# A change to a kernel

A Trainium2 kernel in raw Bass. Each change is traced through the code before it is run; then its result is given, and at the end why.

## The inputs

From the reference program:

~~~python
kernel_name = 'mk_conv_attn_hybrid_d2_conv_nchw96_f8f633'
~~~

The reference program's inputs, by name, type and shape:

~~~text
x: float32 [8, 96, 64, 64]
L0_conv_ln1_g: float32 [96]
L0_conv_ln1_b: float32 [96]
L0_conv_skip_scale: float32 [96]
L0_conv_ln2_g: float32 [96]
L0_conv_ln2_b: float32 [96]
L0_conv_skip_scale2: float32 [96]
L0_conv_in_proj_w: float32 [384, 96]
L0_conv_conv2d_w: float32 [192, 1, 3, 3]
L0_conv_conv2d_b: float32 [192]
L0_conv_x_proj_w: float32 [4, 38, 192]
L0_conv_dt_projs_w: float32 [4, 192, 6]
L0_conv_dt_projs_b: float32 [4, 192]
L0_conv_A_logs: float32 [768, 16]
L0_conv_Ds: float32 [768]
L0_conv_out_norm_g: float32 [192]
L0_conv_out_norm_b: float32 [192]
L0_conv_out_proj_w: float32 [96, 192]
L0_conv_cab_w1: float32 [32, 96, 3, 3]
L0_conv_cab_b1: float32 [32]
L0_conv_cab_w2: float32 [96, 32, 3, 3]
L0_conv_cab_b2: float32 [96]
L0_conv_ca_w1: float32 [3, 96, 1, 1]
L0_conv_ca_b1: float32 [3]
L0_conv_ca_w2: float32 [96, 3, 1, 1]
L0_conv_ca_b2: float32 [96]
L1_attn_Wqkv: float32 [96, 288]
L1_attn_bqkv: float32 [288]
L1_attn_Wff: float32 [96, 96]
L1_attn_bff: float32 [96]
L1_ffn_W1: float32 [384, 96]
L1_ffn_b1: float32 [384]
L1_ffn_W2: float32 [96, 384]
L1_ffn_b2: float32 [96]
~~~

## The kernel

This version passes the check below. Parts that the changes do not touch are left out, as marked.

~~~python
import concourse.bass as bass
import numpy as np
from concourse import mybir
from contextlib import ExitStack
F32 = mybir.dt.float32
BF16 = mybir.dt.bfloat16
F16 = mybir.dt.float16
F8 = mybir.dt.float8e5
ALU = mybir.AluOpType
ACT = mybir.ActivationFunctionType
AX_X = mybir.AxisListType.X
NB, C, H, W = 8, 96, 64, 64
L = H * W
DI = 2 * C
DA = 128
DR = DI - DA
NS = 16
RANK = 6
XR3 = 3 * (RANK + 2 * NS)
NDIR = 4
# ... lines 21 to 27 left out
CH = 512
NCH = L // CH
RPC = CH // W
SC = 1024
NSC = L // SC
PAD = W + 2
CRR = 16
CRC = CRR * W
CONVR = H // CRR
SLOTS = 2
# ... lines 38 to 44 left out
def column_map():
    at, cols = 0, {}
    for name, shape in (
        ("conv_b", (2,)), ("conv_wr", (9,)), ("dt_b", (6,)), ("ln1", (2,)), ("on", (2, 2)),
        ("w_out", (2, C)), ("skip", (1,)), ("ln2", (2,)), ("cab1_b", (1,)), ("cab2_b", (1,)), ("skip2", (1,)), ("ca1", (SQ3,)), ("ca1_b", (1,)),
# ... lines 50 to 63 stand in the diff
def setup_columns():
    at, cols = 0, {}
    for name, shape in (("conv_w", (9,)), ("a_log", (6, NS)), ("ds", (2, NDIR)), ("dt_w", (8, 128)), ("sel", (2, NS)), ("w1_t", (HID,)), ("w2_t", (MT, C))):
        cols[name] = (at, shape)
        at += int(np.prod(shape))
    return cols, at
def build(nc, x, weights, phase_weights, setup_weights, out, gate_dram, gn_dram):
    cols, n_cols = column_map()
    pcols, n_pcols = phase_columns()
    post_col = pcols["cab1"][0]
    scols, n_scols = setup_columns()
    place = [(nc.sbuf_base + 31) // 32 * 32]
    def put(name, shape, dt):
        size = int(np.prod(shape[1:])) * (4 if dt == F32 else 2 if dt in (BF16, F16) else 1)
        t = nc.alloc_sbuf_tensor_at(name, shape, dt, offset=place[0])
        place[0] += (size + 31) // 32 * 32
        return t
    wt = put("wt", [128, n_cols], F32)
    conv_diag = put("conv_diag", [128, 9, 128], F32)
    sel = put("sel", [XR3, 3, NS, 128], BF16)
    dt_w = put("dt_w", [XR3, 3, 8, 128], BF16)
# ... lines 85 to 94 left out
    def at(name, shape, dt, offset):
        return nc.alloc_sbuf_tensor_at(name, shape, dt, offset=base + offset)
    KB16 = L * 4
    B0 = 6 * KB16
    PADB = (PAD * PAD * 4 + 31) // 32 * 32
    B1, B2, C0 = B0 + PADB, B0 + 2 * PADB, B0 + 3 * PADB
    def big(name, slot, parts=128):
        return at(name, [parts, L], F32, slot)
    def col(name, p=128, i=None):
        first, shape = cols[name]
        ap = wt[0:p, first:first + int(np.prod(shape))]
        if len(shape) == 2:
            ap = ap.rearrange("p (a b) -> p a b", a=shape[0])
        if len(shape) == 3:
            ap = ap.rearrange("p (a b c) -> p a b c", a=shape[0], b=shape[1])
        return ap if i is None else ap[:, i:i + 1]
    def phase_col(t, name, p=128):
        first, shape = pcols[name]
        first -= post_col if first >= post_col else 0
        ap = t[0:p, first:first + int(np.prod(shape))]
        if len(shape) == 2:
            ap = ap.rearrange("p (a b) -> p a b", a=shape[0])
        if len(shape) == 3:
            ap = ap.rearrange("p (a b c) -> p a b c", a=shape[0], b=shape[1])
        return ap
    def scol(t, name, p=128):
        first, shape = scols[name]
        ap = t[0:p, first:first + int(np.prod(shape))]
        return ap.rearrange("p (a b) -> p a b", a=shape[0]) if len(shape) == 2 else ap
    x_nat = big("x_nat", 0, C)
    x_tok = at("x_tok", [128, GROUPS, C], F32, KB16)
    gn_t = big("gn_t", 2 * KB16, C)
    cen1 = big("cen1", 3 * KB16, C)
    sq1 = big("sq1", 0, C)
    rs1 = big("rs1", 5 * KB16, C)
    pad = [at(f"pad{i}", [128, PAD, PAD], F32, o) for i, o in enumerate((B0, B1))]
    gate_a = big("gate_a", B2)
    gate_r = big("gate_r", 4 * KB16, DR)
    gn_small = at("gn_small", [C, 64], F32, C0)
    prep_w = at("prep_w", [128, post_col], F32, C0 + 512)
    ua = big("ua", 0)
    ur = big("ur", KB16)
    parts = at("parts", [XR3, NDIR, L], BF16, 2 * KB16)
    conv_acc = big("conv_acc", 5 * KB16)
    hi = at("hi", [XR3, L], BF16, 4 * KB16)
    mid = at("mid", [XR3, L], BF16, 4 * KB16 + KB16 // 2)
    rest = big("rest", 5 * KB16, XR3)
    ya = big("ya", 4 * KB16)
    yr = big("yr", 5 * KB16)
    KB4 = SC * 4
    scan_place = iter(range(B0, B0 + 64 * KB4, KB4))
# ... lines 146 to 150 left out
    yrc = big("yrc", 0, DR)
    sqa = big("sqa", KB16)
    sqr = big("sqr", 2 * KB16, DR)
    rs = big("rs", 3 * KB16)
    gate_a2 = big("gate_a2", B0)
    gate_r2 = big("gate_r2", B1, DR)
    gn_2 = big("gn_2", B2, C)
    x1 = big("x1", KB16, C)
# ... lines 159 to 167 stand in the diff
    x2 = x1
    cen3 = big("cen3", 3 * KB16, C)
    sq3 = big("sq3", 0, C)
    rs3 = big("rs3", 5 * KB16, C)
    tn = big("tn", 4 * KB16, C + 1)
    kv = at("kv", [128, GROUPS, 2 * C], F32, B0)
# ... lines 174 to 176 left out
    x3 = big("x3", 2 * KB16, C)
    KB1 = CH * 2
    h16 = at("h16", [128, 2, MT, CH], F16, B0)
    h16b = at("h16b", [128, 2, MT, CH], F16, B0 + 6 * KB1)
    h8 = at("h8", [128, 2, MT, CH], F8, B0 + 12 * KB1)
    y16 = at("y16", [C, 2, CH], F16, B0 + 15 * KB1)
    y16b = at("y16b", [C, 2, CH], F16, B0 + 17 * KB1)
    q1 = at("q1", [C, 2, CH], F8, B0 + 19 * KB1)
    setup = at("setup", [128, n_scols], F32, 0)
    dt_r = at("dt_r", [XR3, 8, 128], F32, KB16)
    with ExitStack() as ctx:
        ps2 = [ctx.enter_context(nc.psum_tensor(f"ps{i}", [128, SC], F32)) for i in range(4)]
        ps = [[t[:, s * CH:(s + 1) * CH] for s in range(SLOTS)] for t in ps2]
        names = """w_loaded prep_w_in post_w_in setup_act setup_dve setup_pool
        x_nat_in x_tok_in gn_stats gn_dve mean_mm gn_mm gn_act scales_ready x_turned gn_scaled gn_ready gn_out
        ln1_mean_mm ln1_centered ln1_squared ln1_var_mm ln1_log ln1_rsqrt ln1_unit ln1_ready pads_zero
        xi_mm xi_out xr_mm xr_out za_mm za_out zr_mm zr_out gn_stored gates_ready gates_stored
        conv_mm u_ready conv_r ur_ready xp_mm xp_hi xp_rest xp_mid xp_ready
        scan_init pre_mm dt_abs dt_exp dt_ln dt_relu dt_back dt_low dt_log delta_ready du_ready
# ... lines 196 to 202 stand in the diff
        t2_mean_mm t2_centered t2_squared t2_var_mm t2_log t2_rsqrt q1_ready h_mm h_half h_biased h_quant
        y_mm y_half y_biased y_ready stored""".split()
        S = {n: ctx.enter_context(nc.semaphore(n)) for n in names}
        xv = x.rearrange("b c h w -> b c (h w)")
        xt = x.rearrange("b c h w -> b (c h w)").rearrange("b (g p c) -> (b g) p c", p=128, c=C)
        ov = out.rearrange("b c h w -> b c (h w)")
        with nc.Block() as block:
# ... lines 210 to 219 left out
            def _(dve):
                dve.wait_ge(S["w_loaded"], 32)
                for t in range(9):
                    nc.vector.tensor_scalar(conv_diag[:, t, :], col("ident"), scol(setup, "conv_w")[:, t:t + 1],
                                            None, ALU.mult)
                for i, half, lo, hi_ in ((0, 0, 0, 128), (1, 1, 0, 128), (2, 0, 0, 64), (2, 1, 64, 128)):
                    nc.vector.tensor_copy(sel[:, i, :, lo:hi_], scol(setup, "sel", XR3)[:, half, :].unsqueeze(2)
                                          .broadcast_to([XR3, NS, hi_ - lo]))
                src = scol(setup, "dt_w", XR3)
                nc.vector.tensor_copy(dt_w[:, 0, :, :], src).then_inc(S["setup_dve"], 1)
                dve.wait_ge(S["setup_dve"], 1)
                nc.vector.tensor_tensor(dt_r[:, :, :], src, dt_w[:, 0, :, :], ALU.subtract).then_inc(S["setup_dve"], 1)
# ... lines 232 to 235 left out
                nc.vector.tensor_reduce(d_sum[:, :], scol(setup, "ds"), AX_X, ALU.add)
# ... lines 237 to 244 left out
                nc.vector.tensor_scalar(a_neg[:, :, :], a_neg[:, :, :], -1.0, None, ALU.mult)
# ... lines 246 to 248 left out
        def sl(j):
            return slice(j * CH, (j + 1) * CH) if isinstance(j, int) else bass.ds(j * CH, CH)
        def rows(j, by=0):
            return slice(j * RPC + by, j * RPC + by + RPC) if isinstance(j, int) else bass.ds(j * RPC + by, RPC)
        def rc(ap):
            return ap.rearrange("p (r w) -> p r w", w=W)
        def staggered(*stages):
            for t in range(NCH + max(lag for lag, _ in stages)):
                for lag, stage in sorted(stages, key=lambda s: -s[0]):
                    if 0 <= t - lag < NCH:
                        stage(t - lag)
        def wait_free(eng, freed, j, slots=1):
            if j >= slots:
                eng.wait_ge(freed, j - slots + 1)
        def ln_sum(pe, j, src, ready, bank, freed, done):
            pe.wait_ge(ready, j + 1)
            wait_free(pe, freed, j)
            pe.matmul(bank[0:C, :], col("ones_c", C), src[0:C, sl(j)], start=True, stop=True).then_inc(done, 1)
        def ln_center(dve, j, src, bank, mean_mm, cen, centered):
            dve.wait_ge(mean_mm, j + 1)
            dve.tensor_tensor(cen[:, sl(j)], src[0:C, sl(j)], bank[0:C, :], ALU.subtract).then_inc(centered, 1)
# ... lines 270 to 272 left out
        def ln_root(act, j, bank, var_mm, root, logged, done, p=C):
            act.wait_ge(var_mm, j + 1)
            act.activation(root[:, sl(j)], bank[0:p, :], ACT.Ln, bias=col("eps", p)).then_inc(logged, 1)
            act.wait_ge(logged, j + 1)
            act.activation(root[:, sl(j)], root[:, sl(j)], ACT.Exp, scale=-0.5).then_inc(done, 1)
        def ln_unit(dve, j, cen, root, rooted, unit, done):
            dve.wait_ge(rooted, j + 1)
            dve.tensor_tensor(unit[0:C, sl(j)], cen[:, sl(j)], root[:, sl(j)], ALU.mult).then_inc(done, 1)
        def prep_a(img, b):
            bank = dict(zip(("turn0", "turn1", "mean", "za", "var", "zr", "xi", "xr"), sum(ps, [])))
            with nc.Block() as block:
                @block.sync
                def _(sp):
                    sp.dma_start(x_nat[:, :], img(xv)).then_inc(S["x_nat_in"], 16)
                    sp.dma_start(prep_w[:, :], phase_weights[:, 0:post_col]).then_inc(S["prep_w_in"], 16)
                    with sp.Fori(0, GROUPS) as g:
                        sp.dma_start(x_tok[:, bass.ds(g, 1), :].rearrange("p a c -> p (a c)"), xt[bass.ds(b * GROUPS + g, 1)].rearrange("a p c -> (a p) c"))\
                          .then_inc(S["x_tok_in"], 16)
                    sp.wait_ge(S["gn_ready"], NCH)
# ... lines 292 to 297 left out
                def _(act):
                    ln_exp_tables(act)
                    act.wait_ge(S["gn_mm"], 1)
                    act.activation(gn_small[:, 0:32], bank["xr"][0:C, 32:64], ACT.Ln,
                                   bias=col("eps", C)).then_inc(S["gn_act"], 1)
# ... lines 303 to 309 left out
                    def z_out(j):
                        act.wait_ge(S["za_mm"], j + 1)
                        act.copy(gate_a[:, sl(j)], bank["za"]).then_inc(S["za_out"], 1)
                        act.wait_ge(S["zr_mm"], j + 1)
                        act.copy(gate_r[:, sl(j)], bank["zr"][0:DR, :]).then_inc(S["zr_out"], 1)
# ... lines 315 to 319 left out
                def _(dve):
# ... lines 321 to 323 left out
                    dve.wait_ge(S["gn_stats"], NCH)
# ... lines 325 to 330 left out
                    dve.scalar_tensor_tensor(rs1[:, 67:68], rs1[:, 66:67], rs1[:, 66:67], rs1[:, 65:66],
                                             ALU.mult, ALU.add).then_inc(S["gn_dve"], 1)
# ... lines 333 to 336 left out
                    dve.scalar_tensor_tensor(gn_small[:, 32:64], bank["xr"][0:C, 0:32], -1.0, gn_small[:, 0:32],
                                             ALU.mult, ALU.mult).then_inc(S["scales_ready"], 1)
# ... lines 339 to 349 left out
                    def x_out(j):
# ... lines 351 to 353 left out
                        dve.tensor_copy(pad[0][:, rows(j, 1), 1:W + 1], rc(bank["xi"])).then_inc(S["xi_out"], 1)
                        dve.wait_ge(S["xr_mm"], j + 1)
                        dve.tensor_copy(pad[1][:, rows(j, 1), 1:W + 1], rc(bank["xr"])).then_inc(S["xr_out"], 1)
                    staggered((0, normalise),
# ... lines 358 to 362 left out
                def _(pe):
# ... lines 364 to 373 left out
                    w_in = phase_col(prep_w, "w_in", C)
                    def turn(j):
                        wait_free(pe, S["gn_scaled"], j, 2)
                        for q in range(4):
                            mm = pe.transpose(bank[f"turn{j % 2}"][0:C, q * 128:(q + 1) * 128], x_tok[:, 4 * j + q, :],
                                              col("ident"))
                        mm.then_inc(S["x_turned"], 1)
                    def in_proj(j):
                        pe.wait_ge(S["ln1_ready"], j + 1)
                        for name, lo, hi_ in (("xi", 0, 128), ("xr", 128, 256), ("za", 256, 384), ("zr", 384, 512)):
                            wait_free(pe, S[name + "_out"], j)
                            pe.matmul(bank[name], w_in[:, lo:hi_], cen1[:, sl(j)], start=True, stop=True)\
                              .then_inc(S[name + "_mm"], 1)
                    staggered((0, turn),
# ... lines 388 to 392 left out
        def prep_b():
            with nc.Block() as block:
                @block.sync
                def _(sp):
                    sp.wait_ge(S["gates_ready"], NCH)
# ... lines 398 to 402 left out
                def _(pe):
                    with pe.Fori(0, NCH // SLOTS) as pair_of:
                        for s in range(SLOTS):
                            j = pair_of * SLOTS + s
                            pe.wait_ge(S["u_ready"], j + 1)
                            for t in range(9):
                                mm = pe.matmul(ps[0][s], conv_diag[:, t, :],
                                               pad[0][:, rows(j, t // 3), t % 3:t % 3 + W],
                                               start=(t == 0), stop=(t == 8))
                            mm.then_inc(S["conv_mm"], 1)
                    pe.wait_ge(S["u_ready"], NCH + SLOTS)
                    pe.wait_ge(S["ur_ready"], CONVR)
                    for k in range(NDIR):
                        with pe.Fori(0, NCH // SLOTS) as pair_of:
                            for s in range(SLOTS):
                                j = pair_of * SLOTS + s
                                by_col = ua[:, :].rearrange("p (h w) -> p w h", w=W)[:, rows(j), :]
                                pe.wait_ge(S["xp_rest"], k * NCH + j + 1)
                                o = ps[2][s][0:XR3, :]
                                pe.matmul(o, phase_col(prep_w, "w_x3")[:, k, 0, :], ua[:, sl(j)], start=True, stop=False)
                                pe.matmul(rc(o), phase_col(prep_w, "w_x3")[:, k, 1, :], by_col, start=False, stop=False)
                                pe.matmul(o, phase_col(prep_w, "w_x3")[:, k, 2, :], ur[:, sl(j)],
                                          start=False, stop=True).then_inc(S["xp_mm"], 1)
                @block.scalar
                def _(act):
                    act.sem_inc(S["u_ready"], SLOTS)
                    with act.Fori(0, NCH // SLOTS) as pair_of:
                        for s in range(SLOTS):
                            j = pair_of * SLOTS + s
                            act.wait_ge(S["conv_mm"], j + 1)
                            act.activation(ua[:, sl(j)], ps[0][s], ACT.Silu, bias=col("conv_b", 128, 0))\
                               .then_inc(S["u_ready"], 1)
# ... lines 435 to 446 stand in the diff
                    for k in range(NDIR):
                        with act.Fori(0, NCH // SLOTS) as pair_of:
                            for s in range(SLOTS):
# ... lines 450 to 460 stand in the diff
                        acc = rc(conv_acc[:, bass.ds(j * CRC, CRC)])
                        for t in range(9):
                            tap = pad[1][:, bass.ds(j * CRR + t // 3, CRR), t % 3:t % 3 + W]
                            weight = col("conv_wr")[:, t:t + 1]
                            if t == 0:
                                dve.tensor_scalar(acc, tap, weight, None, ALU.mult).then_inc(S["conv_r"], 1)
                            else:
                                dve.wait_ge(S["conv_r"], 9 * j + t)
                                dve.scalar_tensor_tensor(acc, tap, weight, acc, ALU.mult, ALU.add)\
                                   .then_inc(S["conv_r"], 1)
                    dve.sem_inc(S["xp_rest"], SLOTS)
                    for k in range(NDIR):
                        with dve.Fori(0, NCH // SLOTS) as pair_of:
# ... lines 474 to 488 stand in the diff
                if isinstance(c, int):
                    return c if T < 3 else NSC - 1 - c
                return eng.snap(c if T < 3 else c * -1 + (NSC - 1))
            def span(first, n):
                return slice(first, first + n) if isinstance(first, int) else bass.ds(first, n)
            def chunk(t, T, at):
                if T % 3 == 1:
                    return t[:, :].rearrange("p (h w) -> p w h", w=W)[:, span(at * (SC // H), SC // H), :]
                return t[:, span(at * SC, SC)]
            def like(t, T):
                return t.rearrange("p (w h) -> p w h", h=H) if T % 3 == 1 else t
            def part_cols(at, k, q):
                return parts[:, k, span(at * SC + q * CH, CH)]
            def each_chunk(body, eng):
                for T in range(6):
                    body(T, 0, (T - 1, NSC - 1) if T > 0 else None, (T, 1))
                    with eng.Fori(1, NSC - 1) as c:
                        body(T, c, (T, c - 1), (T, c + 1))
                    body(T, NSC - 1, (T, NSC - 2), (T + 1, 0) if T < 5 else None)
            with nc.Block() as block:
                @block.tensor
                def _(pe):
                    pe.sem_inc(S["summed"], CREDIT)
                    def spread(T, at, bank, kind, n):
                        for q in range(2):
                            mm = pe.matmul(bank[:, q * CH:(q + 1) * CH], sel[:, T % 3, n, :],
                                           part_cols(at, 2 * (T // 3) + kind, q), start=True, stop=True)
                        return mm
                    def pre_dt(T, at):
                        ways = [(2 * (T // 3) + T % 3,) * 2] if T % 3 < 2 else \
                            [(2 * (T // 3) + h, 4 + 2 * (T // 3) + h) for h in range(2)]
                        for q in range(2):
                            for i, (k, w) in enumerate(ways):
                                for p in range(3):
                                    mm = pe.matmul(pc[:, q * CH:(q + 1) * CH], dt_w[:, p, w, :],
                                                   part_cols(at, k, q), start=(i == 0 and p == 0),
                                                   stop=(i == len(ways) - 1 and p == 2))
                        mm.then_inc(S["pre_mm"], 1)
                    def add_up(g, n):
# ... lines 528 to 530 left out
                        for q in range(2):
                            mm = pe.matmul(py[:, q * CH:(q + 1) * CH], col("ident"),
                                           state[:, n % RING, q * CH:(q + 1) * CH],
                                           start=(n == 0), stop=(n == NS - 1))
                        mm.then_inc(S["summed"], 1)
# ... lines 536 to 558 left out
                def _(act):
# ... lines 560 to 562 left out
                    def softplus_1(T, g):
                        bias = col("dt_b", 128, T)
                        act.wait_ge(S["pre_mm"], g + 1)
                        act.wait_ge(S["dt_low"], g + CREDIT)
                        act.activation(zexp[:, :], pc[:, :], ACT.Abs, bias=bias).then_inc(S["dt_abs"], 1)
                        act.wait_ge(S["delta_ready"], g + CREDIT)
                        act.activation(relu_v[:, :], pc[:, :], ACT.Relu, bias=bias).then_inc(S["dt_relu"], 1)
# ... lines 570 to 572 left out
                    def softplus_3(g):
                        act.wait_ge(S["dt_exp"], g + 1)
                        act.activation(log_z[:, :], zexp[:, :], ACT.Ln, bias=col("one")).then_inc(S["dt_ln"], 1)
                    def steps(T, c, previous, following):
                        g = c + T * NSC
                        for n in range(NS):
# ... lines 579 to 585 left out
                            act.copy(c_sb[:, n % CRING, :], pc[:, :]).then_inc(S["c_copied"], 1)
# ... lines 587 to 598 left out
                def _(dve):
# ... lines 600 to 603 left out
                    def carry_on(T, g, n):
                        last = SC - 1 if T < 3 else 0
# ... lines 606 to 622 left out
                    def take_y(T, at, g):
# ... lines 624 to 630 left out
                        else:
                            dve.tensor_tensor(y, y, like(py[:, :], T), ALU.add).then_inc(S["y_taken"], 1)
                    def steps(T, c, previous, following):
# ... lines 634 to 642 left out
                        for n in range(NS):
# ... lines 644 to 656 left out
                            dve.tensor_tensor_scan(state[:, n % RING, way], decay[:, n % 2, way], dbu[:, n % 2, way],
                                                   carry[:, n:n + 1], ALU.mult, ALU.add).then_inc(S["scanned"], 1)
# ... lines 659 to 670 left out
                def _(pool):
# ... lines 672 to 678 left out
                    def log_3(g):
                        pool.wait_ge(S["dt_low"], g + 1 + CREDIT)
                        pool.wait_ge(S["dt_ln"], g + 1)
                        pool.tensor_tensor(log_z[:, :], log_z[:, :], zback[:, :], ALU.add)\
                            .then_inc(S["dt_log"], 1)
                    def steps(T, c, previous, following):
                        g = c + T * NSC
                        for n in range(NS):
                            pool.wait_ge(S["carried"], g * NS + n + 1 + CREDIT)
                            pool.wait_ge(S["c_copied"], g * NS + n + 1 + CREDIT)
                            pool.tensor_tensor(state[:, n % RING, :], state[:, n % RING, :], c_sb[:, n % CRING, :],
                                               ALU.mult).then_inc(S["weighted"], 1)
# ... lines 691 to 697 left out
        def post_a(img):
            bank = dict(zip(("yr", "on_mean", "on_var", "out", "ln2_mean", "ln2_var", "cab1_0", "cab1_1"),
                            sum(ps, [])))
            with nc.Block() as block:
                @block.sync
                def _(sp):
# ... lines 704 to 706 left out
                    sp.dma_start(post_w[:, :], phase_weights[:, post_col:n_pcols]).then_inc(S["post_w_in"], 16)
                    sp.wait_ge(S["x1_ready"], NCH)
                    sp.dma_start(x_nat2[:, :], img(xv)).then_inc(S["x_back"], 16)
                @block.tensor
                def _(pe):
                    first = cols["ident"][0] + DR
                    hi_ = wt[:, first:first + 128]
                    def fold(j):
                        turned = yr[:, :].rearrange("p (w h) -> p h w", h=H)[:, rows(j), :]
                        wait_free(pe, S["yr_copied"], j)
                        pe.matmul(bank["yr"], col("ident"), yr[:, sl(j)], start=True, stop=False)
                        pe.matmul(rc(bank["yr"]), hi_, turned, start=False, stop=True).then_inc(S["yr_mm"], 1)
                    def sum_192(j, a, r, name, ready, freed, done):
# ... lines 720 to 722 left out
                        pe.matmul(bank[name], col("ones_di", DR), r[:, sl(j)],
                                  start=False, stop=True).then_inc(done, 1)
                    def out_proj(j):
                        pe.wait_ge(S["gated"], j + 1)
                        wait_free(pe, S["x1_ready"], j)
                        pe.matmul(bank["out"][0:C, :], col("w_out")[:, 0, :], ya[:, sl(j)], start=True, stop=False)
                        pe.matmul(bank["out"][0:C, :], col("w_out", DR)[:, 1, :], yrc[:, sl(j)],
                                  start=False, stop=True).then_inc(S["out_mm"], 1)
                    staggered((0, fold),
                              (1, lambda j: sum_192(j, ya, yrc, "on_mean", S["yr_copied"], S["on_centered"],
                                                    S["on_mean_mm"])),
                              (2, lambda j: sum_192(j, sqa, sqr, "on_var", S["on_squared"], S["on_log"],
                                                    S["on_var_mm"])),
                              (4, out_proj),
                              (5, lambda j: ln_sum(pe, j, x1, S["x1_ready"], bank["ln2_mean"], S["ln2_centered"],
                                                   S["ln2_mean_mm"])),
# ... lines 739 to 753 stand in the diff
                        for t in range(3):
# ... lines 755 to 761 stand in the diff
                    pe.wait_ge(S["ca1_out"], 1)
                    pe.matmul(ps[1][1][0:C, 0:1], col("ca2", SQ3), small[0:SQ3, 17:18], start=True, stop=True)\
                      .then_inc(S["ca2_mm"], 1)
                @block.scalar
                def _(act):
                    ln_exp_tables(act)
                    def yr_copy(j):
                        act.wait_ge(S["yr_mm"], j + 1)
                        act.copy(yrc[:, sl(j)], bank["yr"][0:DR, :]).then_inc(S["yr_copied"], 1)
# ... lines 771 to 774 left out
                    def on_affine(j):
                        act.wait_ge(S["on_unit"], j + 1)
                        act.activation(ya[:, sl(j)], ya[:, sl(j)], ACT.Identity, bias=col("on")[:, 0, 1:2],
                                       scale=col("on")[:, 0, 0:1])
                        act.activation(yrc[:, sl(j)], yrc[:, sl(j)], ACT.Identity, bias=col("on", DR)[:, 1, 1:2],
# ... lines 780 to 786 stand in the diff
                                                    S["on_rsqrt"], 128)),
                              (3, on_affine),
                              (5, lambda j: ln_square(act, j, cen2, S["ln2_centered"], sq2, S["ln2_squared"])),
                              (6, lambda j: ln_root(act, j, bank["ln2_var"], S["ln2_var_mm"], rs2, S["ln2_log"],
                                                    S["ln2_rsqrt"])),
# ... lines 792 to 810 stand in the diff
                    act.wait_ge(S["ca2_mm"], 1)
                    act.activation(small[0:C, 18:19], ps[1][1][0:C, 0:1], ACT.Sigmoid,
# ... lines 813 to 826 stand in the diff
                    def on_center(j):
                        dve.wait_ge(S["on_mean_mm"], j + 1)
                        dve.tensor_tensor(ya[:, sl(j)], ya[:, sl(j)], bank["on_mean"], ALU.subtract)
                        dve.tensor_tensor(yrc[:, sl(j)], yrc[:, sl(j)], bank["on_mean"][0:DR, :], ALU.subtract)\
                           .then_inc(S["on_centered"], 1)
                    def on_unit(j):
                        dve.wait_ge(S["on_rsqrt"], j + 1)
                        dve.tensor_tensor(ya[:, sl(j)], ya[:, sl(j)], rs[:, sl(j)], ALU.mult)
                        dve.tensor_tensor(yrc[:, sl(j)], yrc[:, sl(j)], rs[0:DR, sl(j)], ALU.mult)\
                           .then_inc(S["on_unit"], 1)
                    def gate(j):
# ... lines 838 to 840 left out
                        dve.tensor_tensor(ya[:, sl(j)], ya[:, sl(j)], gate_a2[:, sl(j)], ALU.mult)
                        dve.tensor_tensor(yrc[:, sl(j)], yrc[:, sl(j)], gate_r2[:, sl(j)], ALU.mult)\
                           .then_inc(S["gated"], 1)
                    def skip(j):
                        dve.wait_ge(S["out_mm"], j + 1)
                        dve.scalar_tensor_tensor(x1[:, sl(j)], gn_2[:, sl(j)], col("skip", C), bank["out"][0:C, :],
                                                 ALU.mult, ALU.add).then_inc(S["x1_ready"], 1)
                    staggered((1, on_center), (3, on_unit), (3, gate), (4, skip),
                              (5, lambda j: ln_center(dve, j, x1, bank["ln2_mean"], S["ln2_mean_mm"], cen2,
                                                      S["ln2_centered"])),
                              (7, lambda j: ln_unit(dve, j, cen2, rs2, S["ln2_rsqrt"], cen2, S["ln2_unit"])))
                    dve.wait_ge(S["x_back"], 16)
# ... lines 853 to 862 stand in the diff
        def post_b(img):
            bank = dict(zip(("t1_mean", "t1_var", "kv0", "kv1", "kvt", "m", "f"), sum(ps, [])))
            bank.update(zip(("attn", "t2_mean", "t2_var", "y", "h0", "h1", "h2"), sum(ps, [])))
            with nc.Block() as block:
                @block.sync
                def _(sp):
                    with sp.Fori(0, 4) as i:
                        sp.wait_ge(S["y_ready"], (i + 1) * 2)
                        sp.dma_start(img(ov)[:, bass.ds(i * 2 * CH, 2 * CH)], x3[:, bass.ds(i * 2 * CH, 2 * CH)])\
# ... lines 872 to 874 left out
                def _(pe):
                    def kv_proj(j):
                        pe.wait_ge(S["tn_ready"], j + 1)
                        for i in (2 * j, 2 * j + 1):
                            wait_free(pe, S["kv_copied"], i, 2)
                            for q in range(2):
                                t = 2 * i + q
                                mm = pe.matmul(bank[f"kv{i % 2}"][:, q * 2 * C:(q + 1) * 2 * C],
                                               tn[:, t * 128:(t + 1) * 128], col("w_kv", C + 1),
                                               start=True, stop=True)
                            mm.then_inc(S["kv_mm"], 1)
                    def kv_sum(j):
                        pe.wait_ge(S["kv_copied"], 2 * j + 2)
                        for t in range(4 * j, 4 * j + 4):
                            mm = pe.matmul(bank["kvt"][0:C, 0:C], kv[:, t, C:2 * C], kv[:, t, 0:C],
                                           start=(t == 0), stop=(t == GROUPS - 1))
                        if j == NCH - 1:
                            mm.then_inc(S["kvt_mm"], 1)
                    pe.wait_ge(S["tn_one"], 1)
                    staggered((0, lambda j: ln_sum(pe, j, x2, S["x2_ready"], bank["t1_mean"], S["t1_centered"],
# ... lines 895 to 915 left out
                    def back(j):
                        pe.wait_ge(S["h_quant"], j + 1)
                        wait_free(pe, S["y_half"], j)
                        for m in range(MT):
                            mm = pe.matmul(bank["y"][0:C, :], w2_q[:, m, :], h8[:, j % 2, m, :],
                                           start=(m == 0), stop=(m == MT - 1))
                        mm.then_inc(S["y_mm"], 1)
                    staggered((0, attend),
# ... lines 924 to 929 left out
                def _(act):
                    ln_exp_tables(act)
                    def kv_copy(j):
                        for i in (2 * j, 2 * j + 1):
                            act.wait_ge(S["kv_mm"], i + 1)
                            act.copy(kv[:, 2 * i:2 * i + 2, :],
                                     bank[f"kv{i % 2}"][:, 0:4 * C].rearrange("p (t c) -> p t c", t=2))\
                               .then_inc(S["kv_copied"], 1)
                    staggered((0, lambda j: ln_square(act, j, cen3, S["t1_centered"], sq3, S["t1_squared"])),
# ... lines 939 to 942 left out
                    act.copy(m_sb[:, :], bank["m"][0:C, 0:C]).then_inc(S["m_out"], 1)
                    def half(j):
                        if j >= 2:
                            act.wait_ge(S["h_biased"], j - 1)
                        for m in range(MT):
                            act.wait_ge(S["h_mm"], j * MT + m + 1)
                            act.copy(h16[:, j % 2, m, :], bank[f"h{m}"]).then_inc(S["h_half"], 1)
# ... lines 950 to 955 left out
                    def y_half(j):
# ... lines 957 to 959 left out
                        act.copy(y16[:, j % 2, :], bank["y"][0:C, :]).then_inc(S["y_half"], 1)
# ... lines 961 to 968 left out
                def _(dve):
                    def weigh(j):
                        if j == 0:
                            dve.wait_ge(S["ca_ready"], 1)
                            dve.wait_ge(S["x1_skipped"], NCH)
                        dve.scalar_tensor_tensor(x1[:, sl(j)], cb[:, sl(j)], small[0:C, 18:19], x1[:, sl(j)],
                                                 ALU.mult, ALU.add).then_inc(S["x2_ready"], 1)
# ... lines 976 to 995 left out
                    def bias_relu(j):
                        if j >= 2:
                            dve.wait_ge(S["h_quant"], j - 1)
                        for m in range(MT):
                            dve.wait_ge(S["h_half"], j * MT + m + 1)
                            last = dve.tensor_scalar(h16b[:, j % 2, m, :], h16[:, j % 2, m, :], b1_q[:, m:m + 1],
                                                     0.0, ALU.add, ALU.max)
                        last.then_inc(S["h_biased"], 1)
                    def finish(j):
                        dve.wait_ge(S["y_half"], j + 1)
                        dve.tensor_scalar(y16b[:, j % 2, :], y16[:, j % 2, :], b2_q[:, 0:1], None, ALU.add)\
                           .then_inc(S["y_biased"], 1)
                        dve.wait_ge(S["y_biased"], j + 1)
                        dve.tensor_tensor(x3[:, sl(j)], x3[:, sl(j)], y16b[:, j % 2, :], ALU.add)\
                           .then_inc(S["y_ready"], 1)
                    staggered((0, attended),
# ... lines 1012 to 1014 left out
        with nc.Fori(0, NB) as b:
            def img(ap):
                return ap[bass.ds(b, 1)].rearrange("a c l -> (a c) l")
# ... lines 1018 to 1027 left out
def pack(inputs):
# ... lines 1029 to 1035 left out
    def put(name, value, p0=0):
        t, (first, shape) = (wt, cols[name]) if name in cols else (wp, pcols[name]) if name in pcols else \
            (ws, scols[name])
        value = _np.asarray(value)
        t[p0:p0 + value.shape[0], first:first + int(_np.prod(shape))] = value.reshape(value.shape[0], -1)
    g = {k[len("L0_conv_"):] if k.startswith("L0_conv_") else k: _np.asarray(v) for k, v in inputs.items()}
    cat = _np.concatenate
    wi = g["in_proj_w"].T
    put("w_in", cat([wi[:, :DA], wi[:, DA:DI], wi[:, DA:DI], wi[:, DI:DI + DA], wi[:, DI + DA:], wi[:, DI + DA:]], 1))
    cw = g["conv2d_w"].reshape(DI, 9)
    rem2 = lambda a: cat([a[DA:DI], a[DA:DI]], 0)
    put("conv_w", cw[:DA])
    put("conv_wr", rem2(cw))
    put("conv_b", _np.stack([g["conv2d_b"][:DA], rem2(g["conv2d_b"])], 1))
    wx = _np.zeros((128, NDIR, 3, XR3), _np.float32)
    al = g["A_logs"].reshape(NDIR, DI, NS)
    db = g["dt_projs_b"]
    ds = g["Ds"].reshape(NDIR, DI)
    a6 = _np.zeros((128, 6, NS), _np.float32)
    b6 = _np.zeros((128, 6), _np.float32)
    d2 = _np.zeros((128, 2, NDIR), _np.float32)
    dtw = _np.zeros((XR3, 8, 128), _np.float32)
    for k in range(NDIR):
        half = slice(DR * (k % 2), DR * (k % 2) + DR)
# ... lines 1060 to 1071 left out
        d2[:, 0, k], d2[half, 1, k // 2] = ds[k, :DA], ds[k, DA:]
    put("w_x3", wx)
    put("a_log", a6)
    put("dt_b", b6)
    put("ds", d2)
# ... lines 1077 to 1079 left out
    on = _np.zeros((128, 2, 2), _np.float32)
    on[:, 0, 0], on[:, 0, 1] = g["out_norm_g"][:DA], g["out_norm_b"][:DA]
    on[:DR, 1, 0], on[:DR, 1, 1] = g["out_norm_g"][DA:], g["out_norm_b"][DA:]
    put("on", on)
    wo = _np.zeros((128, 2, C), _np.float32)
    wo[:, 0], wo[:DR, 1] = g["out_proj_w"].T[:DA], g["out_proj_w"].T[DA:]
# ... lines 1086 to 1093 stand in the diff
    put("ca1", g["ca_w1"][:, :, 0, 0].T)
    put("ca1_b", g["ca_b1"][:, None])
    put("ca2", g["ca_w2"][:, :, 0, 0].T)
    put("ca2_b", g["ca_b2"][:, None])
    wq, bq = g["L1_attn_Wqkv"], g["L1_attn_bqkv"]
    put("wq_t", cat([wq[:, :C].T, bq[:C, None]], 1))
    put("w_kv", cat([wq[:, C:], bq[None, C:]], 0))
# ... lines 1101 to 1103 left out
    put("b1", g["L1_ffn_b1"].reshape(MT, 128).T)
    put("w2_t", g["L1_ffn_W2"].T.reshape(MT, 128, C).transpose(1, 0, 2))
# ... lines 1106 to 1109 left out
    put("ones_di", _np.full((128, 128), 1.0 / DI))
    ch = _np.arange(C)
    put("block3", (ch[:, None] // 3 == ch[None] // 3) / 3.0)
    put("groups", (ch[:, None] // 3 == _np.arange(GROUPS)[None]) / 3.0)
    row = _np.arange(XR3)
# ... lines 1115 to 1120 stand in the diff
    put("sel", (half_of[:, None, None] == _np.arange(2)[None, :, None]) &
        (row[:, None, None] % NS == _np.arange(NS)[None, None, :]))
    return wt, wp, ws
def kernel(**inputs):
    import numpy as _np
# ... lines 1126 to 1131 left out
    aps = [nc.dram_tensor(k, a.shape, _mybir.dt.from_np(a.dtype), kind="ExternalInput").ap() for k, a in arrays.items()]
    out = nc.dram_tensor("out", (NB, C, H, W), F32, kind="ExternalOutput").ap()
# ... lines 1134 to 1138 left out
~~~

## The check

Each version is built for the chip and then run in the instruction-level simulator with its race detector on. The run must end, and the outputs must be finite and agree with the reference within bounds. A version can fail by a data race, a semaphore race, a deadlock, NaN or inf, wrong values, a read of memory that it has not written, or a refusal by the build. The simulator fills memory that was never written with NaN and refuses most reads of bytes that still belong to an earlier tile. The race detector takes semaphore waits and drains, with what follows from them, as order. Queue order serves between TensorE's matmuls and transposes, except in the row-tile case below; on another engine it does not order a compute instruction's write after an earlier compute instruction's read, whatever the distance. It also counts as data races, when nothing orders them, two engines on one PSUM bank and 32-partition quadrant, reads included; two matmuls from different row tiles of one tiling mode into one bank and quadrant; and two Pool instructions in which different Q7 cores both read or both write the same 16 partitions, the cores being counted from each operand's start partition. A wait on an engine's compute instruction covers its earlier compute instructions. Most reads of SBUF or PSUM bytes last written under another tensor's name are refused, padding included.

## Change 1, to the kernel above

~~~diff
--- before.py
+++ after.py
@@ -50,14 +50,14 @@
         ("ca2", (C,)), ("ca2_b", (1,)), ("wq_t", (C + 1,)), ("w_kv", (2 * C,)), ("w_ff", (C,)),
         ("bff_row", (C,)), ("b1", (MT,)), ("b2", (1,)),
         ("ident", (128,)), ("ones_c", (C,)), ("ones_di", (128,)), ("block3", (C,)), ("groups", (GROUPS,)),
-        ("minus_ab", (2,)), ("heads", (C,)), ("eps", (1,)), ("one", (1,)),
+        ("minus_ab", (2,)), ("heads", (C,)), ("shifts", (C,)), ("eps", (1,)), ("one", (1,)),
     ):
         cols[name] = (at, shape)
         at += int(np.prod(shape))
     return cols, at
 def phase_columns():
     at, cols = 0, {}
-    for name, shape in (("w_in", (512,)), ("w_x3", (NDIR, 3, XR3)), ("cab1", (9, C)), ("cab2", (3, C))):
+    for name, shape in (("w_in", (512,)), ("w_x3", (NDIR, 3, XR3)), ("cab1", (3, C)), ("cab2", (3, C))):
         cols[name] = (at, shape)
         at += int(np.prod(shape))
     return cols, at
@@ -159,9 +159,10 @@
     cen2 = big("cen2", 2 * KB16, C)
     sq2 = big("sq2", 3 * KB16, C)
     rs2 = big("rs2", 0, C)
-    cpad = at("cpad", [C, PAD, PAD], F32, B0)
+    cpad = at("cpad", [C, H + 2, W], F32, B0)
     hs = at("hs", [C, H + 2, W], F32, B1)
     cb = big("cb", 2 * KB16, C)
+    side = big("side", 3 * KB16, C)
     x_nat2 = big("x_nat2", B2, C)
     small = at("small", [128, 128], F32, C0)
     post_w = at("post_w", [128, n_pcols - post_col], F32, C0 + 512)
@@ -196,7 +197,7 @@
         b_mm c_mm decayed c_copied dbu_ready scanned carried weighted summed y_taken
         back_in yr_mm yr_copied on_mean_mm on_centered on_squared on_var_mm on_log on_rsqrt on_unit on_affine
         gated out_mm x1_ready ln2_mean_mm ln2_centered ln2_squared ln2_var_mm ln2_log ln2_rsqrt ln2_unit
-        cpad_zero ln2_ready hs_zero cab1_mm gelu_out cab2_mm cb_out pooled ca1_mm ca1_out ca2_mm ca_ready
+        cpad_zero side_zero ln2_ready hs_zero cab1_mm sides_out side_mm gelu_out cab2_mm cb_out pooled ca1_mm ca1_out ca2_mm ca_ready
         x_back x1_skipped x2_ready
         t1_mean_mm t1_centered t1_squared t1_var_mm t1_log t1_rsqrt tn_ready tn_one kv_mm kv_copied kvt_mm
         kvt_out m_mm m_out f_mm f_out attn_mm x3_ready
@@ -435,12 +436,12 @@
                             act.activation(gate_a[:, sl(j)], gate_a[:, sl(j)], ACT.Silu)
                             act.activation(gate_r[:, sl(j)], gate_r[:, sl(j)], ACT.Silu)\
                                .then_inc(S["gates_ready"], 1)
-                    with act.Fori(0, CONVR) as j:
-                        act.wait_ge(S["conv_r"], 9 * j + 9)
-                        act.activation(ur[0:DR, bass.ds(j * CRC, CRC)], conv_acc[0:DR, bass.ds(j * CRC, CRC)],
-                                       ACT.Silu, bias=col("conv_b", 128, 1)[0:DR, :])
-                        turned = ur[DR:128, :].rearrange("p (w h) -> p h w", h=H)[:, bass.ds(j * CRR, CRR), :]
-                        act.activation(turned, rc(conv_acc[DR:128, bass.ds(j * CRC, CRC)]), ACT.Silu,
+                        act.wait_ge(S["conv_r"], 9 * pair_of + 9)
+                        part = bass.ds(pair_of * CRC, CRC)
+                        act.activation(ur[0:DR, part], conv_acc[0:DR, part], ACT.Silu,
+                                       bias=col("conv_b", 128, 1)[0:DR, :])
+                        turned = ur[DR:128, :].rearrange("p (w h) -> p h w", h=H)[:, bass.ds(pair_of * CRR, CRR), :]
+                        act.activation(turned, rc(conv_acc[DR:128, part]), ACT.Silu,
                                        bias=col("conv_b", 128, 1)[DR:128, :]).then_inc(S["ur_ready"], 1)
                     act.wait_ge(S["gates_stored"], 32)
                     act.wait_ge(S["gn_stored"], 16)
@@ -450,11 +451,8 @@
                                 j = pair_of * SLOTS + s
                                 act.wait_ge(S["xp_mm"], k * NCH + j + 1)
                                 act.copy(hi[:, sl(j)], ps[2][s][0:XR3, :]).then_inc(S["xp_hi"], 1)
-                        with act.Fori(0, NCH) as j:
-                            act.wait_ge(S["xp_rest"], k * NCH + j + 1 + SLOTS)
-                            if k > 0:
-                                act.wait_ge(S["xp_ready"], (k - 1) * NCH + j + 1)
-                            act.copy(mid[:, sl(j)], rest[:, sl(j)]).then_inc(S["xp_mid"], 1)
+                                act.wait_ge(S["xp_rest"], k * NCH + j + 1 + SLOTS)
+                                act.copy(mid[:, sl(j)], rest[:, sl(j)]).then_inc(S["xp_mid"], 1)
                 @block.vector
                 def _(dve):
                     with dve.Fori(0, CONVR) as j:
@@ -474,15 +472,12 @@
                             for s in range(SLOTS):
                                 j = pair_of * SLOTS + s
                                 dve.wait_ge(S["xp_hi"], k * NCH + j + 1)
-                                if k > 0:
-                                    dve.wait_ge(S["xp_ready"], (k - 1) * NCH + j + 1)
                                 dve.scalar_tensor_tensor(rest[:, sl(j)], hi[:, sl(j)], col("minus_ab", XR3, 0),
                                                          ps[2][s][0:XR3, :], ALU.mult, ALU.add)\
                                    .then_inc(S["xp_rest"], 1)
-                        with dve.Fori(0, NCH) as j:
-                            dve.wait_ge(S["xp_mid"], k * NCH + j + 1)
-                            dve.scalar_tensor_tensor(parts[:, k, sl(j)], mid[:, sl(j)], col("minus_ab", XR3, 1),
-                                                     rest[:, sl(j)], ALU.mult, ALU.add).then_inc(S["xp_ready"], 1)
+                                dve.wait_ge(S["xp_mid"], k * NCH + j + 1)
+                                dve.scalar_tensor_tensor(parts[:, k, sl(j)], mid[:, sl(j)], col("minus_ab", XR3, 1),
+                                                         rest[:, sl(j)], ALU.mult, ALU.add).then_inc(S["xp_ready"], 1)
         def scan():
             pb, pc, py = ps2[0:2], ps2[2], ps2[3]
             def chunk_at(eng, T, c):
@@ -739,15 +734,20 @@
                               (6, lambda j: ln_sum(pe, j, sq2, S["ln2_squared"], bank["ln2_var"], S["ln2_log"],
                                                    S["ln2_var_mm"])))
                     pe.wait_ge(S["post_w_in"], 16)
-                    pe.wait_ge(S["cpad_zero"], NCH + 2)
+                    pe.wait_ge(S["cpad_zero"], 2)
                     def cab1(j):
                         pe.wait_ge(S["ln2_ready"], min(j + 2, NCH))
+                        wait_free(pe, S["sides_out"], j, 2)
+                        for t in range(3):
+                            mm = pe.matmul(bank[f"cab1_{j % 2}"][0:C, :], phase_col(post_w, "cab1", C)[:, t, :],
+                                           cpad[:, rows(j, t), :], start=(t == 0), stop=(t == 2))
+                        mm.then_inc(S["cab1_mm"], 1)
+                    def cab1_sum(j):
+                        pe.wait_ge(S["side_zero"], 2)
+                        pe.wait_ge(S["sides_out"], j + 1)
                         wait_free(pe, S["gelu_out"], j, 2)
-                        for t in range(9):
-                            mm = pe.matmul(bank[f"cab1_{j % 2}"][0:C, :], phase_col(post_w, "cab1", C)[:, t, :],
-                                           cpad[:, rows(j, t // 3), t % 3:t % 3 + W],
-                                           start=(t == 0), stop=(t == 8))
-                        mm.then_inc(S["cab1_mm"], 1)
+                        pe.matmul(ps[2][j % 2][0:C, :], col("shifts", C), side[:, sl(j)],
+                                  start=True, stop=True).then_inc(S["side_mm"], 1)
                     def cab2(j):
                         pe.wait_ge(S["gelu_out"], min(j + 2, NCH))
                         wait_free(pe, S["cb_out"], j, 2)
@@ -755,7 +755,7 @@
                             mm = pe.matmul(ps[0][j % 2][0:C, :], phase_col(post_w, "cab2", C)[:, t, :],
                                            hs[:, rows(j, t), :], start=(t == 0), stop=(t == 2))
                         mm.then_inc(S["cab2_mm"], 1)
-                    staggered((0, cab1), (2, cab2))
+                    staggered((0, cab1), (1, cab1_sum), (3, cab2))
                     pe.wait_ge(S["pooled"], NCH + 1)
                     pe.matmul(ps[1][0][0:SQ3, 0:1], col("ca1", C), small[0:C, 16:17], start=True, stop=True)\
                       .then_inc(S["ca1_mm"], 1)
@@ -780,7 +780,7 @@
                                        scale=col("on", DR)[:, 1, 0:1]).then_inc(S["on_affine"], 1)
                     def ln2_affine(j):
                         act.wait_ge(S["ln2_unit"], j + 1)
-                        act.activation(cpad[:, rows(j, 1), 1:W + 1], rc(cen2[:, sl(j)]), ACT.Identity,
+                        act.activation(cpad[:, rows(j, 1), :], rc(cen2[:, sl(j)]), ACT.Identity,
                                        bias=col("ln2", C, 1), scale=col("ln2", C, 0)).then_inc(S["ln2_ready"], 1)
                     staggered((0, yr_copy), (1, on_square),
                               (2, lambda j: ln_root(act, j, bank["on_var"], S["on_var_mm"], rs, S["on_log"],
@@ -792,19 +792,19 @@
                               (7, ln2_affine))
                     act.wait_ge(S["hs_zero"], 1)
                     def gelu(j):
-                        act.wait_ge(S["cab1_mm"], j + 1)
+                        act.wait_ge(S["side_mm"], j + 1)
                         for i in range(3):
                             dst, src = (slice(1, W), slice(0, W - 1)) if i == 0 else \
                                 (slice(0, W), slice(0, W)) if i == 1 else (slice(0, W - 1), slice(1, W))
                             last = act.activation(hs[32 * i:32 * i + 32, rows(j, 1), dst],
-                                                  rc(bank[f"cab1_{j % 2}"][32 * i:32 * i + 32, :])[:, :, src],
+                                                  rc(ps[2][j % 2][32 * i:32 * i + 32, :])[:, :, src],
                                                   ACT.Gelu, bias=col("cab1_b")[32 * i:32 * i + 32, :])
                         last.then_inc(S["gelu_out"], 1)
                     def cab2_out(j):
                         act.wait_ge(S["cab2_mm"], j + 1)
                         act.activation(cb[:, sl(j)], ps[0][j % 2][0:C, :], ACT.Identity,
                                        bias=col("cab2_b", C)).then_inc(S["cb_out"], 1)
-                    staggered((0, gelu), (2, cab2_out))
+                    staggered((1, gelu), (3, cab2_out))
                     act.wait_ge(S["ca1_mm"], 1)
                     act.activation(small[0:SQ3, 17:18], ps[1][0][0:SQ3, 0:1], ACT.Relu, bias=col("ca1_b", SQ3),
                                    scale=1.0 / L).then_inc(S["ca1_out"], 1)
@@ -813,14 +813,9 @@
                                    bias=col("ca2_b", C)).then_inc(S["ca_ready"], 1)
                 @block.gpsimd
                 def _(pool):
-                    border = cpad[:, :, :].rearrange("p h w -> p (h w)")
-                    sides = border[:, W + 1:W + 1 + (H + 1) * PAD].rearrange("p (r w) -> p r w", w=PAD)
-                    pool.wait_ge(S["gated"], 1)
-                    pool.memset(border[:, 0:PAD + 1], 0.0).then_inc(S["cpad_zero"], 1)
-                    for j in range(NCH):
-                        pool.wait_ge(S["gated"], min(j + 2, NCH))
-                        pool.memset(sides[:, rows(j, 1), 0:2], 0.0).then_inc(S["cpad_zero"], 1)
-                    pool.memset(border[:, (H + 1) * PAD + 1:PAD * PAD], 0.0).then_inc(S["cpad_zero"], 1)
+                    pool.wait_ge(S["gated"], NCH)
+                    pool.memset(cpad[:, 0:1, :], 0.0).then_inc(S["cpad_zero"], 1)
+                    pool.memset(cpad[:, H + 1:H + 2, :], 0.0).then_inc(S["cpad_zero"], 1)
                     pool.memset(hs[:, :, :], 0.0).then_inc(S["hs_zero"], 1)
                 @block.vector
                 def _(dve):
@@ -853,10 +848,23 @@
                     with dve.Fori(0, NCH) as j:
                         dve.scalar_tensor_tensor(x1[:, sl(j)], x1[:, sl(j)], col("skip2", C), x_nat2[:, sl(j)],
                                                  ALU.mult, ALU.add).then_inc(S["x1_skipped"], 1)
-                    for j in range(NCH):
+                    dve.wait_ge(S["ln2_var_mm"], NCH)
+                    side_rows = side[:, :].rearrange("p (r w) -> p r w", w=W)
+                    dve.memset(side_rows[0:32, :, 0:1], 0.0).then_inc(S["side_zero"], 1)
+                    dve.memset(side_rows[64:96, :, W - 1:W], 0.0).then_inc(S["side_zero"], 1)
+                    def sides(j):
+                        dve.wait_ge(S["cab1_mm"], j + 1)
+                        for i in range(3):
+                            dst, src = (slice(1, W), slice(0, W - 1)) if i == 0 else \
+                                (slice(0, W), slice(0, W)) if i == 1 else (slice(0, W - 1), slice(1, W))
+                            last = dve.tensor_copy(rc(side[32 * i:32 * i + 32, sl(j)])[:, :, dst],
+                                                   rc(bank[f"cab1_{j % 2}"][32 * i:32 * i + 32, :])[:, :, src])
+                        last.then_inc(S["sides_out"], 1)
+                    def pool_sum(j):
                         dve.wait_ge(S["cb_out"], j + 1)
                         dve.tensor_reduce(small[0:C, 20 + j:21 + j], cb[:, sl(j)], AX_X, ALU.add)\
                            .then_inc(S["pooled"], 1)
+                    staggered((0, sides), (4, pool_sum))
                     dve.wait_ge(S["pooled"], NCH)
                     dve.tensor_reduce(small[0:C, 16:17], small[0:C, 20:20 + NCH], AX_X, ALU.add)\
                        .then_inc(S["pooled"], 1)
@@ -1086,8 +1094,7 @@
     put("w_out", wo)
     put("skip", g["skip_scale"][:, None])
     put("skip2", g["skip_scale2"][:, None])
-    c1 = g["cab_w1"].reshape(32, C, 9).transpose(1, 2, 0)
-    put("cab1", cat([c1, c1, c1], 2))
+    put("cab1", g["cab_w1"].transpose(1, 2, 3, 0).reshape(C, 3, C))
     put("cab1_b", cat([g["cab_b1"]] * 3)[:, None])
     put("cab2", g["cab_w2"].transpose(3, 1, 2, 0).reshape(C, 3, C))
     put("cab2_b", g["cab_b2"][:, None])
@@ -1115,6 +1122,7 @@
     part = _np.where(row < 6 * NS, row // NS % 3, (row - 6 * NS) // RANK)
     put("minus_ab", -_np.stack([part >= 1, part >= 2], 1).astype(_np.float32))
     put("heads", (ch[:, None] // HD == ch[None] // HD) * float(HD) ** -0.5)
+    put("shifts", ch[:, None] % 32 == ch[None] % 32)
     put("eps", _np.full((128, 1), EPS))
     put("one", _np.full((128, 1), 1.0))
     half_of = _np.where(row < 6 * NS, row // (3 * NS), -1)
~~~

### Trace

1. The hunks in order.
- `column_map` gains `("shifts", (C,))`, so `wt` grows by 96 fp32, or 384 bytes per partition. `phase_columns` cuts `cab1` from (9, C) to (3, C).
- `cpad` becomes [96, 66, 64] at B0. `side`, [96, 4096], is new at 3*KB16.
- New semaphores are `side_zero`, `sides_out` and `side_mm`.
- prep_b, ScalarE: the `ur` loop moves into the gate pair loop, and the `mid` loop merges into the `hi` loop with its `xp_ready` wait removed.
- prep_b, VectorE: the `parts` loop merges into the `rest` loop, also losing an `xp_ready` wait.
- post_a, TensorE: `cab1` uses 3 taps, `cab1_sum` writes `ps[2][j % 2]`, and `cab2` moves to lag 3.
- post_a, ScalarE: `ln2_affine` writes full rows, and `gelu` reads `ps[2]`.
- post_a, GpSimd: two `cpad` row memsets remain.
- post_a, VectorE: two `side` memsets, `sides` and `pool_sum`.
- `pack`: a new `cab1` layout and `shifts`.

2. Moved `ur` silu. NCH = 8 and SLOTS = 2, so `pair_of` runs 0..3; CONVR = 64/16 = 4, the same count. Waits are `conv_r` >= 9, 18, 27, 36, and VectorE increments nine times per trip. Could this stall? The printed VectorE convolution loop waits only on its own `conv_r`, so it never needs ScalarE. Slices `pair_of * CRC` cover 0, 1024, 2048, 3072. `ur_ready` ends at 4, which `pe.wait_ge(S["ur_ready"], CONVR)` needs.

3. Merged split loop, progress. For (k, j): TensorE needs `xp_rest` >= k*8+j+1, where the credit is 2, so rest(j-2). ScalarE copies `hi`, then waits for rest(j) through `k * NCH + j + 1 + SLOTS`, then copies `mid`. VectorE waits for `hi`(j), writes `rest`, waits for `mid`(j) and writes `parts`. Trip (0,0): mm, hi, rest, mid, parts; each need precedes. The last, (3,7), is alike. There is no cycle.

4. The removed waits. Does anything order rest(k,j) after parts(k-1,j), which reads the same `rest` bytes on the same engine? VectorE queue order does not count here. Take (1,0): rest waits `xp_hi` >= 9. Before hi(1,0), ScalarE waited for rest(0,7) in order to do mid(0,7). A wait on rest(0,7) covers earlier VectorE work, including parts(0,0). For (1,7): hi(1,7) follows mid(1,6), which waited for rest(1,6), issued after parts(0,7). So the order exists through `act.wait_ge(S["xp_rest"], k * NCH + j + 1 + SLOTS)`.

5. Same question for `mid` and `hi`. mid(k,j) overwrites what parts(k-1,j) read. It waits for rest(k,j), issued after parts(k-1,j), so it is covered. hi(k,j) overwrites what rest(k-1,j) read; ScalarE already waited for that one at mid(k-1,j). parts reads `rest` from its own engine, but `xp_mid` follows ScalarE's wait for that very rest.
PSUM: ScalarE's read of `ps[2][s]` ends before VectorE's through `xp_hi`, and TensorE returns to the bank after rest(j-2). The next hi uses the other bank. First trip: `rest` overlies `conv_acc`, and all `ur` activations precede hi(0,0) and are covered by `xp_hi`; `parts` overlies `gn_t`, and ScalarE waited `gn_stored`.

6. `cpad`. It takes 66*64*4 = 16896 bytes, within PADB = 17440. Row 0 and row 65 come from GpSimd, rows 1..64 from `ln2_affine`, each full width, so every byte has a writer under this name. `gate_a2` shares B0: `ln2_affine`(j) covers elements 512j+64 up to 512j+576, chunks j and j+1. It waits `ln2_unit` >= j+1; ln_unit(j) is issued at tick j+7, gate(j+1) at j+4, so the reads are covered. GpSimd waits `gated` >= 8 before row 0 and before `hs`, which overlies `gate_r2`. `cpad_zero` reaches 2 and TensorE waits for 2. cab1(j) reads up to row 8j+9, owned by affine(j+1): `min(j + 2, NCH)` fits.

7. `side` overlies `sq2` and `rs`. VectorE waits `ln2_var_mm` >= 8, the last read of `sq2`. Its own reads of `rs` precede ln_center, whose `ln2_centered` let ScalarE write `sq2`; the chain back to VectorE orders them. Written bytes: columns 1..63 of partitions 0..31 plus memset column 0; all of 32..63; columns 0..62 of 64..95 plus memset column 63. Nothing stays unwritten. `side_zero` >= 2 and `sides_out` >= j+1 both precede the matmul.

8. Banks. `ps[2][0]` is `ln2_mean` and `ps[2][1]` is `ln2_var`. Could cab1_sum(1), with `ln2_ready` waited for only up to 3 on TensorE, hit ScalarE still reading `ln2_var` in ln_root(7)? It waits `sides_out` >= 2, and before any `sides` VectorE ran ln_unit(7), which waited `ln2_rsqrt` >= 8, the end of ln_root(7). The Ln read is therefore done. VectorE's `ln2_mean` reads are earlier in its own stream and covered by `sides_out`.
`ps[3]`: cab1(j) for j >= 2 waits `sides_out` >= j-1, the release of that bank. `ps[2]` reuse waits `gelu_out` >= j-1. The Trainium skill says two engines on one bank and quadrant collide even when both read.

9. Progress in post_a. Tick t on TensorE: cab2(t-3), cab1_sum(t-1), cab1(t). cab2(j) at j+3 needs gelu(j+1), which needs cab1_sum(j+1) at tick j+2: earlier. On ScalarE gelu(j+1) is at tick j+2, before cab2_out(j) at j+3. On VectorE sides(t) follows pool_sum(t-4), which needs cab2(t-4), at TensorE tick t-1; that needs cab1_sum(t-3) at t-2, and sides(t-3). All earlier. For t = 4: pool_sum(0) needs cab2(0) at tick 3, needing gelu(1), sides(1). Last: cab2(7) at tick 10 needs `gelu_out` 8, from cab1_sum(7) at tick 8. `pooled` still reaches 8, then 9. `x_back` needs only `x1_ready`.

10. Values. The reshape of (cin, kh, kw, cout) to (C, 3, C) puts kw*32+cout on the output partition, with tap t as kh; `cpad` row offset t matches. Group 0 moves right by one, group 2 left by one, with zero edges: the padded convolution. `shifts` sums k % 32 == m % 32 and gives three equal copies, which `gelu` and the threefold `cab1_b` expect. `shifts` is stored through `put` at 96 rows and 96 columns. The accumulation group is three matmuls, start at t = 0, stop at t = 2, alone in its bank.

11. Legality. `tensor_copy` takes one PSUM input and fp32 SBUF output, both starting at 0, 32 or 64. GpSimd touches only SBUF. Row-split views stay inside a partition. `post_col` does not move, and `post_w` shrinks. The scan tiles are left out, so the SBUF total cannot be formed; growth is 384 bytes.

12. Weighing. No fault was followed to a failure. The riskiest new access is VectorE's `rest` overwrite without its old wait, closed by ScalarE's `xp_rest` wait ahead of `xp_hi`; next is `ps[2][1]`, closed by ln_unit(7)'s wait on `ln2_rsqrt`. The unseen space total is a small remaining risk. The forecast is a pass.

Verdict before the run: it passes the check (chance of passing: 88 in 100).

### Result

The version passed the check.

## Why change 1 passed

A near version failed with a data race:

~~~text
RaceCondition: Serialization hazard (Pool instruction with Q7 core 4 writing SBUF partitions 64-79 then Pool instruction with Q7 core 0 writing SBUF partitions 64-79): the earlier instruction is Pool instruction #441 and engine Pool is only synchronized with Pool instructions through #439 when the current instruction issues; two Q7 cores both reading, or both writing, the same 16 SBUF partitions at the same time can corrupt data and hang the Pool engine (seen on trn2 hardware). Make the Pool engine wait for the earlier instruction's completion before it issues the current one.
Earlier instruction:
[cut]
~~~

From that version to this one:

~~~diff
--- before.py
+++ after.py
@@ -744,4 +744,5 @@
                         mm.then_inc(S["cab1_mm"], 1)
                     def cab1_sum(j):
+                        pe.wait_ge(S["side_zero"], 2)
                         pe.wait_ge(S["sides_out"], j + 1)
                         wait_free(pe, S["gelu_out"], j, 2)
@@ -816,8 +817,4 @@
                     pool.memset(cpad[:, 0:1, :], 0.0).then_inc(S["cpad_zero"], 1)
                     pool.memset(cpad[:, H + 1:H + 2, :], 0.0).then_inc(S["cpad_zero"], 1)
-                    pool.wait_ge(S["ln2_var_mm"], NCH)
-                    rows_of = side[:, :].rearrange("p (r w) -> p r w", w=W)
-                    pool.memset(rows_of[0:32, :, 0:1], 0.0).then_inc(S["side_zero"], 1)
-                    pool.memset(rows_of[64:96, :, W - 1:W], 0.0).then_inc(S["side_zero"], 1)
                     pool.memset(hs[:, :, :], 0.0).then_inc(S["hs_zero"], 1)
                 @block.vector
@@ -852,5 +849,8 @@
                         dve.scalar_tensor_tensor(x1[:, sl(j)], x1[:, sl(j)], col("skip2", C), x_nat2[:, sl(j)],
                                                  ALU.mult, ALU.add).then_inc(S["x1_skipped"], 1)
-                    dve.wait_ge(S["side_zero"], 2)
+                    dve.wait_ge(S["ln2_var_mm"], NCH)
+                    side_rows = side[:, :].rearrange("p (r w) -> p r w", w=W)
+                    dve.memset(side_rows[0:32, :, 0:1], 0.0).then_inc(S["side_zero"], 1)
+                    dve.memset(side_rows[64:96, :, W - 1:W], 0.0).then_inc(S["side_zero"], 1)
                     def sides(j):
                         dve.wait_ge(S["cab1_mm"], j + 1)
~~~

The easiest place to break was clearing the two edge columns of `side`. The groups start at partitions 0 and 64. This version clears them on VectorE with `dve.memset(side_rows[64:96, :, W - 1:W], 0.0)`, after `dve.wait_ge(S["ln2_var_mm"], NCH)`, which orders it after the last read of `sq2`.

The near version used Pool: `pool.memset(rows_of[64:96, :, W - 1:W], 0.0)`. The rule, from the check and the message: Q7 cores count from the operand's start partition, and two cores must not both write the same 16 partitions unless Pool first waits for the earlier instruction's completion. The near version's `pool.wait_ge(S["ln2_var_mm"], NCH)` stands between the memsets but waits on TensorE, which issues those matmuls before its own wait on `cpad_zero`, so it gives no such order. From start 64, core 0 writes 64-79. The `cpad` memsets start at 0 and cover 96 partitions, so core 4 writes 64-79. The message names core 4 first, core 0 second, with Pool synchronized only through #439 while the earlier instruction is #441. The earlier one is likely the `cpad[:, H + 1:H + 2, :]` memset; `rows_of[0:32]` never reaches 64-79.

Here Pool's three printed post_a memsets, two on `cpad` and one on `hs`, all start at partition 0, so each core keeps the same partitions. TensorE also waits `side_zero` >= 2 before reading `side`.

On a chip. No chip run of this version is shown, and a pass in the simulator leaves that open.

The trace in hindsight. Step 7 comes closest to deciding it: it orders the VectorE memsets after `sq2` and `rs` and shows every byte of `side` written. It does not ask why VectorE does the clearing. Step 11 covers Pool with "GpSimd touches only SBUF" and leaves out the core count from each start partition, the fault of the near version. Step 6 names the Pool memsets but also skips it: all start at 0 over 96 partitions, so the count closes at once.

The pass settles the doubts over the removed `xp_ready` waits (steps 4 and 5), the reuse of `ps[2]` (step 8) and the space total of step 11, which rested on left-out lines. Those passes are the build's and the simulator's only.

To carry over. When clears on Pool are added or moved, count the Q7 cores from each operand's start partition against all other Pool instructions that no wait or drain orders with them: a memset starting at 64 after a 96-partition one starting at 0 needs a wait for the earlier one's completion, an explicit drain, or another engine.
